# Rescheduling the last attention chunk: the expert threshold search, the top-score broadcast and the V projection across the tensor, vector and scalar engines

A Trainium2 kernel in raw Bass, reviewed for correctness before it was run.

## The reference

~~~python
import numpy as np
import jax
import jax.numpy as jnp
def _softmax(x, axis=-1):
    return jax.nn.softmax(x, axis=axis)
def _gelu(x):
    return jax.nn.gelu(x, approximate=True)
def _silu(x):
    return jax.nn.silu(x)
def _sigmoid(x):
    return jax.nn.sigmoid(x)
def _layernorm(x, axis=-1, eps=1e-05):
    m = jnp.mean(x, axis=axis, keepdims=True)
    v = jnp.var(x, axis=axis, keepdims=True)
    return (x - m) / jnp.sqrt(v + eps)
def _scatter_add(tgt, idx, src, axis=0):
    return tgt.at[idx].add(src)
def _segment_sum(src, seg, n):
    return jax.ops.segment_sum(src, seg, n)
kernel_name = 'mk_prb_d1_jaxref_r2_45f734'
def setup_inputs(seed: int=0):
    np.random.seed(seed)
    _w = jnp.asarray
    def _L0_attn_setup():
        import jax, jax.numpy as jnp
        import numpy as np
        NUM_HEADS = 16
        WINDOW = 64
        def _rel_pos_bias(rel_bias, window):
            coords = jnp.arange(window)
            rel = coords[:, None] - coords[None, :] + (window - 1)
            bias = rel_bias[rel]
            return jnp.transpose(bias, (2, 0, 1))
        key = jax.random.key(seed)
        ks = jax.random.split(key, 5)
        B, S, D = (8, 2048, 512)
        x = jax.random.normal(ks[0], (B, S, D), dtype=jnp.float32)
        qkv_w = jax.random.normal(ks[1], (D, 3 * D), dtype=jnp.float32) * (1.0 / np.sqrt(D))
        qkv_b = jnp.zeros((3 * D,), dtype=jnp.float32)
        proj_w = jax.random.normal(ks[2], (D, D), dtype=jnp.float32) * (1.0 / np.sqrt(D))
        proj_b = jnp.zeros((D,), dtype=jnp.float32)
        rel_bias = jax.random.normal(ks[3], (2 * WINDOW - 1, NUM_HEADS), dtype=jnp.float32) * 0.02
        return {'x': x, 'qkv_w': qkv_w, 'qkv_b': qkv_b, 'proj_w': proj_w, 'proj_b': proj_b, 'rel_bias': rel_bias}
    _L0_attn_in = _L0_attn_setup()
    def _L0_ffn_setup():
        import jax, jax.numpy as jnp
        import numpy as np
        B, T, C, H, E = (4, 1024, 512, 1024, 8)
        CAPACITY_FACTOR = 1.0
        key = jax.random.key(seed)
        ks = jax.random.split(key, 5)
        scale = 0.02
        return {'x': jax.random.normal(ks[0], (B, T, C), dtype=jnp.float32), 'Wg': jax.random.normal(ks[1], (E, C), dtype=jnp.float32) * scale, 'W1': jax.random.normal(ks[2], (E, H, C), dtype=jnp.float32) * scale, 'W2': jax.random.normal(ks[3], (E, C, H), dtype=jnp.float32) * scale, 'W3': jax.random.normal(ks[4], (E, H, C), dtype=jnp.float32) * scale}
    _L0_ffn_in = _L0_ffn_setup()
    _d = {'L0_attn_x': _L0_attn_in['x'], 'L0_attn_qkv_w': _L0_attn_in['qkv_w'], 'L0_attn_qkv_b': _L0_attn_in['qkv_b'], 'L0_attn_proj_w': _L0_attn_in['proj_w'], 'L0_attn_proj_b': _L0_attn_in['proj_b'], 'L0_attn_rel_bias': _L0_attn_in['rel_bias'], 'L0_ffn_Wg': _L0_ffn_in['Wg'], 'L0_ffn_W1': _L0_ffn_in['W1'], 'L0_ffn_W2': _L0_ffn_in['W2'], 'L0_ffn_W3': _L0_ffn_in['W3']}
    _x0 = _d['L0_attn_x']
    _d['L0_attn_x'] = jax.random.normal(jax.random.fold_in(jax.random.key(seed), 1), (2, 4096, 512), dtype=_x0.dtype)
    del _x0
    return _d
def reference(L0_attn_x, L0_attn_qkv_w, L0_attn_qkv_b, L0_attn_proj_w, L0_attn_proj_b, L0_attn_rel_bias, L0_ffn_Wg, L0_ffn_W1, L0_ffn_W2, L0_ffn_W3):
    def _L0_attn_ref(x, qkv_w, qkv_b, proj_w, proj_b, rel_bias):
        import jax, jax.numpy as jnp
        import numpy as np
        NUM_HEADS = 16
        WINDOW = 64
        def _rel_pos_bias(rel_bias, window):
            coords = jnp.arange(window)
            rel = coords[:, None] - coords[None, :] + (window - 1)
            bias = rel_bias[rel]
            return jnp.transpose(bias, (2, 0, 1))
        B, S, D = x.shape
        H, W = (NUM_HEADS, WINDOW)
        hd = D // H
        nW = S // W
        scale = 1.0 / np.sqrt(hd)
        xw = x.reshape(B, nW, W, D)
        qkv = xw @ qkv_w + qkv_b
        qkv = qkv.reshape(B, nW, W, 3, H, hd)
        q, k, v = (qkv[..., 0, :, :], qkv[..., 1, :, :], qkv[..., 2, :, :])
        attn = jnp.einsum('bnqhd,bnkhd->bnhqk', q, k) * scale
        attn = attn + _rel_pos_bias(rel_bias, W)[None, None]
        attn = jax.nn.softmax(attn, axis=-1)
        out = jnp.einsum('bnhqk,bnkhd->bnqhd', attn, v)
        out = out.reshape(B, S, D)
        return out @ proj_w + proj_b
    def _L0_ffn_ref(x, Wg, W1, W2, W3):
        import jax, jax.numpy as jnp
        import numpy as np
        B, T, C, H, E = (4, 1024, 512, 1024, 8)
        CAPACITY_FACTOR = 1.0
        b, t, c = x.shape
        e = Wg.shape[0]
        n = b * t
        capacity = max(1, int(CAPACITY_FACTOR * n / e))
        x_flat = x.reshape(n, c)
        scores = (x_flat @ Wg.T).T
        top_vals, token_idx = jax.lax.top_k(scores, capacity)
        token_w = jax.nn.softmax(top_vals, axis=-1)
        xg = x_flat[token_idx]
        h = jax.nn.silu(jnp.einsum('eic,ehc->eih', xg, W1)) * jnp.einsum('eic,ehc->eih', xg, W3)
        y = jnp.einsum('eih,ech->eic', h, W2) * token_w[..., None]
        out = jnp.zeros_like(x_flat).at[token_idx.reshape(-1)].add(y.reshape(-1, c))
        return out.reshape(b, t, c)
    x = L0_attn_x
    xn = _layernorm(x, axis=-1)
    x = x + _L0_attn_ref(xn, L0_attn_qkv_w, L0_attn_qkv_b, L0_attn_proj_w, L0_attn_proj_b, L0_attn_rel_bias) + _L0_ffn_ref(xn, L0_ffn_Wg, L0_ffn_W1, L0_ffn_W2, L0_ffn_W3)
    return x
_drawn_inputs = setup_inputs
def setup_inputs(seed=0):
    import zlib
    import numpy as np
    out = dict(_drawn_inputs(seed))
    spreads = {'L0_attn_qkv_b': (0.0, 0.1), 'L0_attn_proj_b': (0.0, 0.1)}
    factors = {'L0_attn_rel_bias': 27.386,
     'L0_ffn_Wg': 8.0,
     'L0_ffn_W1': 8.0,
     'L0_ffn_W2': 8.0,
     'L0_ffn_W3': 8.0}
    for name, (base, spread) in spreads.items():
        noise = np.random.default_rng([zlib.crc32(name.encode()), seed]).standard_normal(out[name].shape)
        drawn = base * np.exp(spread * noise) if base else spread * noise
        out[name] = jnp.asarray(drawn.astype(out[name].dtype))
    for name, factor in factors.items():
        out[name] = (out[name] * factor).astype(out[name].dtype)
    return out
~~~

## The kernel before

This version passed the check below.

Parts that the change does not touch are left out, as marked.

~~~python
from contextlib import ExitStack
import concourse.bass as bass
from concourse import mybir
from concourse.alu_op_type import AluOpType as ALU
ACT = mybir.ActivationFunctionType
AX = mybir.AxisListType
F32 = mybir.dt.float32
F32R = mybir.dt.float32r
BF16 = mybir.dt.bfloat16
I32 = mybir.dt.int32
U32 = mybir.dt.uint32
P = 128
N = 8192
C = 512
KC = C // P
T = 512
NCH = N // T
TT = T // P
W = 64
HD = 32
H = C // HD
G = 4
E = 8
F = 1024
FM = F // P
CAP = N // E
NT = N // P
NS = CAP // P
GATE_COLS = 32
HG = 8
GROUPS = NT // HG
SCALE = HD ** -0.5
EPS = 1e-5
# ... lines 34 to 37 left out
class Lists:
    def __init__(self, nc, ctx):
        def sb(name, shape, dt=F32):
            return ctx.enter_context(nc.sbuf_tensor(name, shape, dt))
        def sem(name):
            return ctx.enter_context(nc.semaphore(name))
# ... lines 44 to 60 left out
STEPS = 4
# ... lines 62 to 111 left out
def attention_block(nc, d, lists):
    ctx = ExitStack()
    with ctx:
        def sb(name, shape, dt=F32):
            return ctx.enter_context(nc.sbuf_tensor(name, shape, dt))
        def sem(name):
            return ctx.enter_context(nc.semaphore(name))
# ... lines 119 to 149 left out
        RAW = [x_res[:, 0:2, :].rearrange("p a b -> p (a b)"), x_res[:, 2:4, :].rearrange("p a b -> p (a b)"),
               pn_sb[:, :, :, :].rearrange("p t h k -> p (t h k)")]
        ps = ctx.enter_context(nc.psum_tensor("ps", [P, 8, 512], F32))
        QB, KB, SP, OT = 0, 1, 2, 4
        V_BANK, P_BANK, X_BANK, G_BANK = (5, 6, 7, 5), (6, 7, 5, 6), (7, 5, 6, QB), 5
        LAST_BANK = (6, 7, 6, 7)
        SEARCH, TOTAL, POS_T, WGT_T = 5, 6, KB, QB
# ... lines 157 to 306 left out
            pool.wait_ge(consts, 15)
            layernorm_rstd(0)
            pool.wait_ge(raw_lo, ALL_SPLIT)
            chunk(0, first=True)
            with pool.Fori(1, NCH - 1) as c:
                chunk(c)
            chunk(NCH - 1, last=True)
            softmax(G * NCH - 1)
            residual(NCH - 1)
            for j in range(2):
                pool.wait_ge(wgt_part_ready, j + 1)
                nc.gpsimd.tensor_tensor(lists.wgt[:, :, :], lists.wgt[:, :, :], lists.wgt_parts[:, :, :, j], ALU.subtract).then_inc(wgt_rest_ready, 1)
            pool.wait_ge(xn_ready, TT * NCH)
            pool.wait_ge(lists.idx_ready, 1)
            gather(nc, pool, lists, d["xn_rows"], 0, 0)
        @block.scalar
        def _(act):
            def split_hi(u):
                act.wait_ge(raw_in[u % 3], 16 * (u // 3 + 1))
                nc.scalar.activation(units[u][1], RAW[u % 3], ACT.Copy).then_inc(raw_hi, 1)
            def xt_hi_part(c):
                for k in range(KC):
                    act.wait_ge(xt_mm, KC * c + k + 1)
                    nc.scalar.activation(xt_hi[:, k, :], ps[:, X_BANK[k], :], ACT.Copy).then_inc(xt_hi_ready, 1)
            def step(s, g, c, scores, qk, pv, next_x, both=False):
                if qk:
                    act.wait_ge(q_mm, s + 1)
                    if scores:
                        act.wait_ge(s_mm, 2 * s)
                    nc.scalar.activation(q_sb[:, :], ps[:, QB, :], ACT.Identity, bias=qk_bias[:, g:g + 1]).then_inc(q_ready, 1)
                if pv:
                    act.wait_ge(pt_mm, 2 * (s - 2) + 2)
                    if not isinstance(s, int) or s >= 3:
                        act.wait_ge(o_mm, s - 2)
                    for out, src in diagonal_blocks(0):
                        i = nc.scalar.activation(out, src, ACT.Copy)
                    i.then_inc(pta_ready, 1)
                    if both:
                        for out, src in diagonal_blocks(1):
                            i = nc.scalar.activation(out, src, ACT.Copy)
                        i.then_inc(ptb_ready, 1)
                if scores:
                    act.wait_ge(sub_ready, s)
                    nc.scalar.activation(p_sb[:, :, :, :], s_sb[:, :, :, :], ACT.Exp).then_inc(exp_ready, 1)
                if qk:
                    act.wait_ge(k_mm, s + 1)
                    for h in range(4 if both else 2):
                        r = slice(HD * h, HD * (h + 1))
                        i = nc.scalar.activation(k_diag[r, :, h, :], ps[r, KB, :].rearrange("p (w k) -> p w k", k=W),
                                                 ACT.Identity, bias=qk_bias[r, G + g:G + g + 1])
                        if h == 1:
                            i.then_inc(ka_ready, 1)
                        if h == 3:
                            i.then_inc(kb_ready, 1)
                if next_x:
                    xt_hi_part(c + 1)
                if pv:
                    act.wait_ge(o_mm, s - 1)
                    m = (g + 2) % G
                    if m == 0 and not (isinstance(s, int) and s < 6):
                        act.wait_ge(p_mm, TT * (c if g == 2 else c + 1))
                    nc.scalar.activation(ot_hi[:, m, :], ps[:, OT, :], ACT.Copy).then_inc(o_hi_ready, 1)
            def chunk(c, first=False):
                for g in range(G):
                    s = G * c + g
                    step(s, g, c, scores=not (first and g == 0), qk=True, pv=not (first and g < 2), next_x=(g == 3))
            split_hi(0)
            split_hi(1)
            xt_hi_part(0)
            for u in range(2, ALL_SPLIT):
                split_hi(u)
            act.wait_ge(const_in, 96)
            act.wait_ge(consts, 15)
            chunk(0, first=True)
            with act.Fori(1, NCH - 1) as c:
                chunk(c)
            for g in range(G):
                step(G * (NCH - 1) + g, g, NCH - 1, scores=True, qk=True, pv=True, next_x=False, both=True)
                if g == 2:
                    act.wait_ge(top_ready, 1)
                    nc.scalar.activation(exps[:, :], gate_s[:, :], ACT.Exp, bias=top[:, 0:1]).then_inc(exps_ready, 1)
            step(G * NCH, 0, NCH, scores=True, qk=False, pv=True, next_x=False, both=True)
            step(G * NCH + 1, 1, NCH, scores=False, qk=False, pv=True, next_x=False, both=True)
            act.wait_ge(wgt_t_mm, 1)
            for e in range(E):
                i = nc.scalar.activation(lists.wgt[:, e, :].rearrange("p (c j) -> p c j", j=TT),
                                         ps[:, WGT_T, :].rearrange("p (j c e) -> p e c j", j=TT, e=E)[:, e], ACT.Copy)
            i.then_inc(wgt_copied, 1)
            act.wait_ge(wgt_copied, 1)
            for j in range(3):
                if j >= 1:
                    act.wait_ge(wgt_rest_ready, j)
                nc.scalar.activation(lists.wgt_parts[:, :, :, j], lists.wgt[:, :, :], ACT.Copy).then_inc(wgt_part_ready, 1)
        @block.tensor
        def _(pe):
            def xt(c):
                pe.wait_ge(xn_ready, TT * (c + 1))
                for k in range(KC):
                    if isinstance(c, int) and c == 1 and k == 0:
                        pe.wait_ge(v_ready, TT)
                    if k < 3 and (not isinstance(c, int) or c >= 2):
                        pe.wait_ge(out_ready, TT * (c - 2) + k + 2)
                    if k == 3 and (not isinstance(c, int) or c >= 1):
                        pe.wait_ge(q_ready, G * c)
                    for t in range(TT):
# ... lines 412 to 421 left out
            def scores(s):
# ... lines 423 to 428 left out
                for t in range(TT):
# ... lines 430 to 434 left out
                    if t % 2:
                        i.then_inc(s_mm, 1)
            def project_q(s, g):
                if not isinstance(s, int) or s >= 1:
                    pe.wait_ge(q_ready, s)
# ... lines 440 to 443 left out
            def project_k(s, g):
# ... lines 445 to 450 left out
                i.then_inc(k_mm, 1)
            def project_v(c, t, last=False):
                bank = (LAST_BANK if last else V_BANK)[t]
                if t == 0:
                    pe.wait_ge(gate_sb_ready, c + 1)
                if last and t >= 2:
                    pe.wait_ge(v_ready, TT * c + t - 1)
                elif t == 3:
# ... lines 459 to 463 left out
            def probs_t(s):
                pe.wait_ge(norm_ready, s + 1)
                if isinstance(s, int) and s == G * NCH - 1:
                    pe.wait_ge(pta_ready, s)
                    pe.wait_ge(ptb_ready, s)
                else:
                    pe.wait_ge(s_ready, 2 * s + 4)
                for t in range(TT):
# ... lines 472 to 474 left out
                    if t % 2:
                        i.then_inc(pt_mm, 1)
            def pv(s, m):
                pe.wait_ge(pta_ready, s + 1)
                pe.wait_ge(ptb_ready, s + 1)
# ... lines 480 to 487 left out
            def project_out(c, t, last=False):
                bank = (LAST_BANK if last else P_BANK)[t]
                if t == 0:
                    pe.wait_ge(o_ready, G * (c + 1))
                    if isinstance(c, int) and c == NCH - 1:
                        pe.wait_ge(out_ready, TT * c)
                    else:
                        pe.wait_ge(v_ready, TT * (c + 2))
                elif last and t >= 2:
                    pe.wait_ge(out_ready, TT * c + t - 1)
                elif t == 3:
# ... lines 499 to 503 left out
            def chunk(c, first=False):
# ... lines 505 to 511 left out
                pe.wait_ge(xt_ready, KC * (c + 1))
                project_q(s, 0)
                if not first:
                    probs_t(s - 2)
                project_k(s, 0)
                if not first:
                    pv(s - 2, 2)
                    gate(c)
                else:
                    pe.wait_ge(raw_lo, V_SPLIT)
                    project_v(c, 0)
                    project_v(c, 1)
                scores(s)
                project_q(s + 1, 1)
                if not first:
                    project_v(c, 0)
                    probs_t(s - 1)
                project_k(s + 1, 1)
                if not first:
                    pv(s - 1, 3)
                    project_v(c, 1)
                else:
                    pe.wait_ge(raw_lo, ALL_SPLIT)
                project_v(c, 2)
                project_v(c, 3)
                scores(s + 1)
                if not first:
                    for t in range(TT - 1):
                        project_out(c - 1, t)
                project_q(s + 2, 2)
                probs_t(s)
                project_k(s + 2, 2)
                pe.wait_ge(v_ready, TT * (c + 1))
                pv(s, 0)
                if not first:
                    project_out(c - 1, TT - 1)
                scores(s + 2)
                project_q(s + 3, 3)
                probs_t(s + 1)
                project_k(s + 3, 3)
                xt(c + 1)
                pv(s + 1, 1)
            def row_matmul(out, lhs, rhs):
                return nc.tensor.matmul(out, lhs, rhs, start=True, stop=True)
            def count(i):
                pe.wait_ge(part_counts, i + 1)
                row_matmul(ps[:, SEARCH, 0:3], same[:, :], cnt[:, :]).then_inc(count_mm, 1)
            def last_chunk():
                c, s = NCH - 1, G * (NCH - 1)
                scores(s - 1)
                gate(c)
                project_q(s, 0)
                probs_t(s - 2)
                project_k(s, 0)
                pv(s - 2, 2)
                scores(s)
                project_q(s + 1, 1)
                probs_t(s - 1)
                project_k(s + 1, 1)
                count(0)
                pe.wait_ge(top_rows, 1)
                nc.tensor.transpose(ps[0:1, SEARCH, P:2 * P], top[:, 0:1], ident[:, :]).then_inc(top_t_mm, 1)
                pv(s - 1, 3)
                count(1)
                pe.wait_ge(top_row_ready, 1)
                row_matmul(ps[:, SEARCH, P:P + 1], top_row[0:1, :], one[0:1, 0:1]).then_inc(top_mm, 1)
                for t in range(TT):
                    project_v(c, t, last=True)
                    count(2 + t)
                scores(s + 1)
                count(6)
                for t in range(TT):
                    project_out(c - 1, t, last=True)
                    count(7 + t)
                project_q(s + 2, 2)
                count(11)
                probs_t(s)
                project_k(s + 2, 2)
                count(12)
                pe.wait_ge(v_ready, TT * (c + 1))
                pv(s, 0)
                scores(s + 2)
                count(13)
                project_q(s + 3, 3)
                count(14)
                probs_t(s + 1)
                project_k(s + 3, 3)
                count(15)
                pv(s + 1, 1)
                scores(s + 3)
                pe.wait_ge(gt_eq_ready, 2)
                row_matmul(ps[:, SEARCH, 0:1], same[:, :], cnt[:, 0:1]).then_inc(room_mm, 1)
                row_matmul(ps[:, SEARCH, 1:2], earlier[:, :], cnt[:, 1:2]).then_inc(room_mm, 1)
                probs_t(s + 2)
                pv(s + 2, 2)
                pe.wait_ge(chosen_ready, 1)
                row_matmul(ps[:, SEARCH, 2:3], earlier[:, :], cnt[:, 2:3]).then_inc(base_mm, 1)
                pe.wait_ge(ka_ready, G * NCH)
                pe.wait_ge(kb_ready, G * NCH)
                pe.wait_ge(pos_ready, 1)
                for t in range(TT):
                    i = nc.tensor.transpose(ps[:, POS_T, P * t:P * (t + 1)], pos[:, P * t:P * (t + 1)], ident[:, :])
                i.then_inc(pos_t_mm, 1)
                probs_t(s + 3)
                pe.wait_ge(total_part, 1)
                pe.wait_ge(out_ready, TT * c)
                row_matmul(ps[:, TOTAL, 0:1], same[:, :], esum[:, :]).then_inc(total_mm, 1)
                pv(s + 3, 3)
                pe.wait_ge(wgt_ready, 1)
                for t in range(TT):
                    i = nc.tensor.transpose(ps[:, WGT_T, P * t:P * (t + 1)], exps[:, P * t:P * (t + 1)], ident[:, :])
                i.then_inc(wgt_t_mm, 1)
                for t in range(TT):
                    project_out(c, t, last=True)
                    if t == 1:
                        for g in range(GROUPS):
                            compact(nc, pe, lists, ps[:, SEARCH, :], 0, g)
            pe.wait_ge(consts, 15)
            xt(0)
            chunk(0, first=True)
            with pe.Fori(1, NCH - 1) as c:
                chunk(c)
            last_chunk()
        @block.vector
        def _(dve):
            def split_lo(u):
                _, hi, lo = units[u]
                dve.wait_ge(raw_hi, u + 1)
                nc.vector.tensor_tensor(lo, RAW[u % 3], hi.bitcast(F32), ALU.subtract).then_inc(raw_lo, 1)
            def layernorm_stats(c):
                if isinstance(c, int) and c == 0:
                    dve.wait_ge(x_first_in, 16)
                else:
                    dve.wait_ge(x_loaded, 16 * (c + 1))
                for t in range(TT):
                    if isinstance(c, int) and c == 0 and t == 2:
                        dve.wait_ge(x_loaded, 16)
                    i = nc.vector.bn_stats(stats[:, t, :], x_in[:, t, :])
# ... lines 650 to 670 left out
            def gate_rows(c):
# ... lines 672 to 674 left out
                nc.vector.tensor_copy(g_sb[:, :], ps[:, G_BANK, :]).then_inc(gate_sb_ready, 1)
            def scale_and_bias(s, m):
                for b in range(2):
                    dve.wait_ge(s_mm, 2 * s + b + 1)
                    if b == 0 and (not isinstance(s, int) or s >= 1):
                        dve.wait_ge(exp_ready, s)
                    nc.vector.scalar_tensor_tensor(
# ... lines 682 to 686 left out
                nc.vector.tensor_reduce(s_max[:, :], s_sb[:, :, :, :].rearrange("p t h k -> p (t h) k"), AX.X, ALU.max).then_inc(max_ready, 1)
            def normaliser(s):
                dve.wait_ge(exp_ready, s + 1)
                nc.vector.tensor_reduce(s_sum[:, :], p_sb[:, :, :, :].rearrange("p t h k -> p (t h) k"), AX.X, ALU.add).then_inc(sum_ready, 1)
# ... lines 691 to 694 left out
            def finish_rows(c, t, last=False):
                if t == 0:
                    dve.wait_ge(res_ready, c + 1)
                dve.wait_ge(p_mm, TT * c + t + 1)
                nc.vector.tensor_tensor(x_res[:, t, :], ps[:, (LAST_BANK if last else P_BANK)[t], :], x_res[:, t, :],
                                        ALU.add).then_inc(out_ready, 1)
            def probs_t_part(s):
# ... lines 702 to 706 left out
                i.then_inc(ptb_ready, 1)
            def k_part(s, g):
                dve.wait_ge(k_mm, s + 1)
                for h in (2, 3):
# ... lines 711 to 713 left out
                i.then_inc(kb_ready, 1)
            def v_part(c, t, last=False):
                if t == 0 and (not isinstance(c, int) or c >= 1):
                    dve.wait_ge(o_mm, G * c)
                dve.wait_ge(v_mm, TT * c + t + 1)
                nc.vector.tensor_tensor(v_sb[:, t, :], ps[:, (LAST_BANK if last else V_BANK)[t], :], v_bias[:, :],
                                        ALU.add).then_inc(v_ready, 1)
            def o_lo_part(s, m):
                dve.wait_ge(o_hi_ready, s + 1)
                nc.vector.tensor_tensor(ot_lo[:, m, :], ps[:, OT, :], ot_hi[:, m, :].bitcast(F32), ALU.subtract).then_inc(o_ready, 1)
            def chunk(c, first=False):
                s = G * c
                if not first:
                    scale_and_bias(s - 1, 3)
                    probs_t_part(s - 2)
                    normaliser(s - 1)
                k_part(s, 0)
                if first:
                    v_part(c, 0)
                    v_part(c, 1)
                else:
                    o_lo_part(s - 2, 2)
                    gate_rows(c)
                layernorm_stats(c + 1)
                scale_and_bias(s, 0)
                if not first:
                    probs_t_part(s - 1)
                normaliser(s)
                k_part(s + 1, 1)
                layernorm_apply(c + 1)
                if not first:
                    o_lo_part(s - 1, 3)
                for t in range(2 if first else 0, TT):
                    v_part(c, t)
                scale_and_bias(s + 1, 1)
                if not first:
                    for t in range(TT - 1):
                        finish_rows(c - 1, t)
                probs_t_part(s)
                normaliser(s + 1)
                k_part(s + 2, 2)
                o_lo_part(s, 0)
                if not first:
                    finish_rows(c - 1, TT - 1)
                scale_and_bias(s + 2, 2)
                probs_t_part(s + 1)
                normaliser(s + 2)
                k_part(s + 3, 3)
                xt_lo_part(c + 1)
                o_lo_part(s + 1, 1)
            steps = [0]
            def then(i):
                steps[0] += 1
                i.then_inc(select_step, 1)
                dve.wait_ge(select_step, steps[0])
            v = nc.vector
            def threshold_float():
                then(v.tensor_scalar(flip[:, :], cand[:, :], 31, 0x7FFFFFFF, ALU.arith_shift_right, ALU.bitwise_and))
                then(v.scalar_tensor_tensor(thr[:, :], cand[:, :], -1, flip[:, :], ALU.bitwise_xor, ALU.bitwise_xor))
            def take_bits(i):
                dve.wait_ge(count_mm, i + 1)
                then(v.tensor_scalar(reach[:, :], ps[:, SEARCH, 0:3], float(CAP), 0.0, ALU.is_ge, ALU.add, accum_out=kept[:, :]))
                then(v.tensor_copy(kept_i[:, :], kept[:, :]))
                then(v.scalar_tensor_tensor(key[:, :], kept_i[:, :], 30 - 2 * i, key[:, :], ALU.logical_shift_left, ALU.bitwise_or))
            def search(i):
                if i > 0:
                    take_bits(i - 1)
                then(v.scalar_tensor_tensor(cand[:, :], pattern[:, :], 30 - 2 * i, key[:, 0:1].to_broadcast([P, 3]),
                                            ALU.logical_shift_left, ALU.bitwise_or))
                threshold_float()
                for j in range(3):
                    n = v.tensor_scalar(hits[:, j, :], gate_s[:, :], thr[:, j:j + 1].bitcast(F32), 0.0, ALU.is_ge, ALU.add,
                                        accum_out=cnt[:, j:j + 1])
                n.then_inc(part_counts, 1)
            def last_chunk():
                c, s = NCH - 1, G * (NCH - 1)
                scale_and_bias(s - 1, 3)
                gate_rows(c)
                normaliser(s - 1)
                o_lo_part(s - 2, 2)
                scale_and_bias(s, 0)
                dve.wait_ge(scores_in, 128)
                then(v.tensor_tensor(gate_s[:, :], gate_s[:, :], above[:, :], ALU.add))
                then(v.tensor_tensor(ties[:, :], ties[:, :], upto[:, :], ALU.add))
                then(v.tensor_tensor(gate_s[:, :], gate_s[:, :], ties[:, :], ALU.add))
                v.tensor_reduce(top[:, :], gate_s[:, :], AX.X, ALU.max).then_inc(top_rows, 1)
                search(0)
                normaliser(s)
                dve.wait_ge(top_t_mm, 1)
                then(v.tensor_reduce(top_e[0:1, :], ps[0:1, SEARCH, P:2 * P].rearrange("p (c e) -> p e c", e=E), AX.X, ALU.max))
                v.tensor_copy(top_row[0:1, :].rearrange("p (c e) -> p c e", e=E),
                              top_e[0:1, :].unsqueeze(1).to_broadcast([1, NCH, E])).then_inc(top_row_ready, 1)
                search(1)
                o_lo_part(s - 1, 3)
                dve.wait_ge(top_mm, 1)
                v.tensor_scalar(top[:, :], ps[:, SEARCH, P:P + 1], -1.0, None, ALU.mult).then_inc(top_ready, 1)
                search(2)
                for t in range(TT):
                    v_part(c, t, last=True)
                    search(3 + t)
                scale_and_bias(s + 1, 1)
                search(7)
                for t in range(TT):
                    finish_rows(c - 1, t, last=True)
                    search(8 + t)
                search(12)
                normaliser(s + 1)
                search(13)
                o_lo_part(s, 0)
                search(14)
                scale_and_bias(s + 2, 2)
                search(15)
                normaliser(s + 2)
                take_bits(15)
                then(v.tensor_copy(cand[:, :], key[:, 0:1].to_broadcast([P, 3])))
                threshold_float()
                bound = thr[:, 0:1].bitcast(F32)
                v.tensor_scalar(above[:, :], gate_s[:, :], bound, 0.0, ALU.is_gt, ALU.add, accum_out=cnt[:, 0:1]).then_inc(gt_eq_ready, 1)
                v.tensor_scalar(ties[:, :], gate_s[:, :], bound, 0.0, ALU.is_equal, ALU.add, accum_out=cnt[:, 1:2]).then_inc(gt_eq_ready, 1)
                o_lo_part(s + 1, 1)
                scale_and_bias(s + 3, 3)
                dve.wait_ge(gt_eq_ready, 2)
                then(v.tensor_tensor_scan(upto[:, :], ones_row[:, :], ties[:, :], 0.0, ALU.mult, ALU.add))
                dve.wait_ge(room_mm, 2)
                then(v.tensor_scalar(room[:, 0:1], ps[:, SEARCH, 0:1], -1.0, float(CAP), ALU.mult, ALU.add))
                then(v.tensor_tensor(room[:, 1:2], room[:, 0:1], ps[:, SEARCH, 1:2], ALU.subtract))
                then(v.scalar_tensor_tensor(ties[:, :], upto[:, :], room[:, 1:2], ties[:, :], ALU.is_le, ALU.mult))
                v.scalar_tensor_tensor(above[:, :], above[:, :], 1.0, ties[:, :], ALU.mult, ALU.add,
                                       accum_out=cnt[:, 2:3]).then_inc(chosen_ready, 1)
                normaliser(s + 3)
                dve.wait_ge(chosen_ready, 1)
                then(v.tensor_tensor_scan(upto[:, :], ones_row[:, :], above[:, :], 0.0, ALU.mult, ALU.add))
                dve.wait_ge(base_mm, 1)
                then(v.tensor_scalar(room[:, 0:1], ps[:, SEARCH, 2:3], -1.0 - N, None, ALU.add))
                then(v.scalar_tensor_tensor(upto[:, :], upto[:, :], room[:, 0:1], above[:, :], ALU.add, ALU.mult))
                v.tensor_scalar(pos[:, :], upto[:, :], float(N), None, ALU.add).then_inc(pos_ready, 1)
                dve.wait_ge(exps_ready, 1)
                v.scalar_tensor_tensor(exps[:, :], exps[:, :], 1.0, above[:, :], ALU.mult, ALU.mult,
                                       accum_out=esum[:, :]).then_inc(total_part, 1)
                o_lo_part(s + 2, 2)
                by_expert = "p (j c e) -> p e c j"
                dve.wait_ge(pos_t_mm, 1)
                then(v.tensor_copy(pos_i[:, :], ps[:, POS_T, :]))
                then(v.tensor_scalar(part_i[:, :], pos_i[:, :], P - 1, None, ALU.bitwise_and))
                def to_experts(out, flat):
                    for e in range(E):
                        n = v.tensor_copy(out[:, e, :].rearrange("p (c j) -> p c j", j=TT),
                                          flat.rearrange(by_expert, j=TT, e=E)[:, e])
                    return n
                then(to_experts(lists.slot_b, part_i[:, :]))
                dve.wait_ge(total_mm, 1)
                dve.wait_ge(total_part, 1)
                then(v.tensor_copy(room[:, 1:2], ps[:, TOTAL, 0:1]))
                then(v.reciprocal(room[:, 1:2], room[:, 1:2]))
                v.tensor_scalar(exps[:, :], exps[:, :], room[:, 1:2], None, ALU.mult).then_inc(wgt_ready, 1)
                then(v.tensor_scalar(part_i[:, :], pos_i[:, :], 7, None, ALU.logical_shift_right))
                then(to_experts(lists.slot_a, part_i[:, :]))
                dve.wait_ge(xn_stored, 16 * NCH)
                dve.wait_ge(xt_mm, KC * NCH)
                slots_one_hot(nc, dve, lists, 0, 0)
                o_lo_part(s + 3, 3)
                slots_one_hot(nc, dve, lists, 0, 1)
                places_one_hot(nc, dve, lists, 0)
# ... lines 877 to 906 left out
def expert_block(nc, d, lists):
    ctx = ExitStack()
    with ctx:
        def sb(name, shape, dt=F32):
            return ctx.enter_context(nc.sbuf_tensor(name, shape, dt))
        def sem(name):
            return ctx.enter_context(nc.semaphore(name))
        HALVES = 2
# ... lines 915 to 921 left out
        ps = ctx.enter_context(nc.psum_tensor("ps_e", [P, 8, 512], F32))
        DOWN, LISTS = 4, 7
# ... lines 924 to 929 left out
        UNITS = FM + FM // 2
# ... lines 931 to 935 left out
        AHEAD = UNITS - FM
# ... lines 937 to 939 left out
        def _(sp):
            def load_unit(e, u):
                n = UNITS * e + u
                if not isinstance(n, int) or n >= 2:
                    sp.wait_ge(w_ready, n - 1)
                src = d["w13"][e, u] if u < FM else d["w2"][e, u - FM]
                sp.dma_start(raw[u % 2], src).then_inc(w_in[u % 2], 16)
            for u in range(2, UNITS):
# ... lines 948 to 952 left out
        def _(pool):
# ... lines 954 to 957 left out
            def scatter(q, par, tile0):
                for t in range(TT):
                    pool.wait_ge(y_ready, TT * q + t + 1)
                    if t == 0 and (not isinstance(q, int) or q >= 1):
                        pool.wait_ge(scattered, 16 * TT * q)
                    pool.nop(nofuse=True)
# ... lines 964 to 985 left out
        def _(act):
            def split_hi(e, u):
                n = UNITS * e + u
                act.wait_ge(w_in[u % 2], 16 * (UNITS // 2 * e + u // 2 + 1))
                if not isinstance(e, int) or e >= 1:
                    if u < FM:
                        act.wait_ge(up3_mm, FM * (HALVES * e - 1) + u + 1)
                    else:
                        act.wait_ge(y_mm, TT * HALVES * e)
                nc.scalar.activation(unit_views(u)[0], raw[u % 2], ACT.Copy).then_inc(w_hi_ready, 1)
# ... lines 996 to 999 left out
            def half(e, q, hf, par, splits, last=False):
                for m in range(FM):
# ... lines 1002 to 1007 left out
                    if not isinstance(q, int) or q >= 1:
                        if m < FM - 1:
                            act.wait_ge(down_mm, (FM - 1) * (q - 1) + m + 1)
                        else:
                            act.wait_ge(y_mm, TT * q)
                    nc.scalar.activation(h_hi[:, m, :], hm[:, m % 2, :], ACT.Copy).then_inc(h_hi_ready, 1)
# ... lines 1014 to 1017 left out
                for t in range(TT):
                    act.wait_ge(y_mm, TT * q + t + 1)
                    if t == 0 and isinstance(q, int) and q == 0:
                        act.wait_ge(lists.out_stored, 16 * NCH)
                    elif t == 0:
# ... lines 1023 to 1025 left out
            def expert(e, par, first=False, last=False):
                q = HALVES * e
                half(e, q, 0, par, first_splits(0) if first else [(e, FM + i) for i in range(FM // 2)])
                half(e, q + 1, 1, par, [] if last else [(e + 1, i) for i in range(FM)], last=last)
            split_hi(0, 0)
            xgt_hi_part(0)
# ... lines 1032 to 1041 left out
        def _(pe):
            def xgt(q):
                pe.wait_ge(lists.xg_in, 16 * TT * (q + 1))
                for k in range(KC):
                    if k % 2 == 0 and (not isinstance(q, int) or q >= 1):
                        pe.wait_ge(hm_ready, FM * q - 1 + k // 2)
                    for t in range(TT):
                        i = nc.tensor.transpose(ps[:, k, P * t:P * (t + 1)], xg[:, t, P * k:P * (k + 1)], ident[:, :])
                    i.then_inc(xgt_mm, 1)
            def up(q, e, first_half, next_list=False):
                pe.wait_ge(xgt_ready, KC * (q + 1))
                for m in range(FM):
# ... lines 1054 to 1057 left out
                    for j, s in ((0, up1_mm), (1, up3_mm)):
# ... lines 1059 to 1061 left out
                        i.then_inc(s, 1)
                        if next_list and j == 0:
                            if m == 0 and (not isinstance(q, int) or q >= 1):
                                pe.wait_ge(y_ready, TT * q)
                            compact(nc, pe, lists, ps[:, LISTS, :], e + 1, m)
            def down(q, e, first_half, next_list=False, tiles=(range(TT),)):
# ... lines 1068 to 1071 left out
                for some in tiles:
                    for k in range(FM):
                        pe.wait_ge(h_ready, FM * q + k + 1)
                        if first_half and k % 2 == 0:
                            pe.wait_ge(w_ready, UNITS * e + FM + k // 2 + 1)
                        for t in some:
# ... lines 1078 to 1084 left out
            def expert(e, last=False):
# ... lines 1086 to 1090 left out
                if not last:
                    xgt(q + 2)
                down(q + 1, e, False, tiles=((0, 1), (2, 3)) if last else (range(TT),))
            xgt(0)
            expert(0)
# ... lines 1096 to 1099 left out
        def _(dve):
# ... lines 1101 to 1110 left out
            def half(q, splits, lists_of=None, first=False):
# ... lines 1112 to 1115 left out
                for m in range(FM):
                    n = FM * q + m
                    if lists_of is not None:
                        if m == 0 and not first:
                            slots_one_hot(nc, dve, lists, lists_of, 0)
                        if m == 0 and first:
                            pass
                        elif m < GROUPS - 1:
                            slots_one_hot(nc, dve, lists, lists_of, m + 1)
                        else:
                            take_sums(nc, dve, lists, ps[:, LISTS, :], lists_of)
                    dve.wait_ge(silu_ready, n + 1)
# ... lines 1128 to 1132 left out
            def expert(e, par, first=False, last=False, second_next=True):
                q = HALVES * e
                half(q, first_splits(0) if first else [(e, FM + i) for i in range(FM // 2)], lists_of=None if last else e + 1, first=first)
                if not last:
                    expert_list(nc, dve, lists, e + 1, 1 - par, scattered)
                xgt_lo_part(q + 1)
                if second_next:
                    places_one_hot(nc, dve, lists, e + 2)
                    weights_one_hot(nc, dve, lists, e + 2)
                half(q + 1, [] if last else [(e + 1, i) for i in range(FM)])
                if not last:
                    xgt_lo_part(q + 2)
# ... lines 1145 to 1155 left out
def build_kernel(nc, x, wqk, wv, wp, wg, rel, qkb, vb, pb, same, earlier, w13, w2, out):
    ctx = ExitStack()
    with ctx:
        lists = Lists(nc, ctx)
        xn = nc.dram_tensor("xn_rows", [N, C], F32, kind="Internal").ap()
        gate = nc.dram_tensor("gate_rows", [4, P, T], F32, kind="Internal").ap()
# ... lines 1162 to 1167 left out
def kernel(L0_attn_x, L0_attn_qkv_w, L0_attn_qkv_b, L0_attn_proj_w, L0_attn_proj_b, L0_attn_rel_bias,
# ... lines 1169 to 1199 left out
    args = [nc.dram_tensor(name, a.shape, mybir.dt.from_np(a.dtype), kind="ExternalInput").ap()
            for name, a in arrays.items()]
    args.append(nc.dram_tensor("out_rows", (N, C), F32, kind="ExternalOutput").ap())
# ... lines 1203 to 1206 left out
~~~

## The change

The change shortens the last attention chunk, in which the per-expert top-k threshold search is interleaved with the remaining attention work. The half of `k_diag` for the chunk's first step moves from the scalar engine to the vector engine. The first search rounds start earlier, the maximum-score exchange is spread between them, and `project_v(c, 0)` is brought forward, so that most `count(i)` and `search(i)` round trips are covered by attention work on the other engine.

~~~diff
--- before.py
+++ after.py
@@ -349,9 +349,9 @@
                     act.wait_ge(sub_ready, s)
                     nc.scalar.activation(p_sb[:, :, :, :], s_sb[:, :, :, :], ACT.Exp).then_inc(exp_ready, 1)
                 if qk:
                     act.wait_ge(k_mm, s + 1)
-                    for h in range(4 if both else 2):
+                    for h in range(4 if both and g > 0 else 2):
                         r = slice(HD * h, HD * (h + 1))
                         i = nc.scalar.activation(k_diag[r, :, h, :], ps[r, KB, :].rearrange("p (w k) -> p w k", k=W),
                                                  ACT.Identity, bias=qk_bias[r, G + g:G + g + 1])
                         if h == 1:
@@ -571,34 +571,39 @@
                 count(0)
                 pe.wait_ge(top_rows, 1)
                 nc.tensor.transpose(ps[0:1, SEARCH, P:2 * P], top[:, 0:1], ident[:, :]).then_inc(top_t_mm, 1)
                 pv(s - 1, 3)
+                project_v(c, 0, last=True)
                 count(1)
                 pe.wait_ge(top_row_ready, 1)
                 row_matmul(ps[:, SEARCH, P:P + 1], top_row[0:1, :], one[0:1, 0:1]).then_inc(top_mm, 1)
-                for t in range(TT):
-                    project_v(c, t, last=True)
-                    count(2 + t)
+                project_v(c, 1, last=True)
+                count(2)
+                project_v(c, 2, last=True)
+                count(3)
+                project_v(c, 3, last=True)
+                count(4)
                 scores(s + 1)
-                count(6)
+                count(5)
                 for t in range(TT):
                     project_out(c - 1, t, last=True)
-                    count(7 + t)
+                    count(6 + t)
                 project_q(s + 2, 2)
-                count(11)
+                count(10)
                 probs_t(s)
                 project_k(s + 2, 2)
-                count(12)
+                count(11)
                 pe.wait_ge(v_ready, TT * (c + 1))
                 pv(s, 0)
                 scores(s + 2)
+                count(12)
+                project_q(s + 3, 3)
                 count(13)
-                project_q(s + 3, 3)
-                count(14)
                 probs_t(s + 1)
                 project_k(s + 3, 3)
+                count(14)
+                pv(s + 1, 1)
                 count(15)
-                pv(s + 1, 1)
                 scores(s + 3)
                 pe.wait_ge(gt_eq_ready, 2)
                 row_matmul(ps[:, SEARCH, 0:1], same[:, :], cnt[:, 0:1]).then_inc(room_mm, 1)
                 row_matmul(ps[:, SEARCH, 1:2], earlier[:, :], cnt[:, 1:2]).then_inc(room_mm, 1)
@@ -788,43 +793,46 @@
             def last_chunk():
                 c, s = NCH - 1, G * (NCH - 1)
                 scale_and_bias(s - 1, 3)
                 gate_rows(c)
+                k_part(s, 0)
                 normaliser(s - 1)
                 o_lo_part(s - 2, 2)
-                scale_and_bias(s, 0)
                 dve.wait_ge(scores_in, 128)
                 then(v.tensor_tensor(gate_s[:, :], gate_s[:, :], above[:, :], ALU.add))
                 then(v.tensor_tensor(ties[:, :], ties[:, :], upto[:, :], ALU.add))
                 then(v.tensor_tensor(gate_s[:, :], gate_s[:, :], ties[:, :], ALU.add))
+                scale_and_bias(s, 0)
+                search(0)
                 v.tensor_reduce(top[:, :], gate_s[:, :], AX.X, ALU.max).then_inc(top_rows, 1)
-                search(0)
                 normaliser(s)
+                search(1)
+                o_lo_part(s - 1, 3)
                 dve.wait_ge(top_t_mm, 1)
                 then(v.tensor_reduce(top_e[0:1, :], ps[0:1, SEARCH, P:2 * P].rearrange("p (c e) -> p e c", e=E), AX.X, ALU.max))
                 v.tensor_copy(top_row[0:1, :].rearrange("p (c e) -> p c e", e=E),
                               top_e[0:1, :].unsqueeze(1).to_broadcast([1, NCH, E])).then_inc(top_row_ready, 1)
-                search(1)
-                o_lo_part(s - 1, 3)
+                v_part(c, 0, last=True)
+                search(2)
                 dve.wait_ge(top_mm, 1)
                 v.tensor_scalar(top[:, :], ps[:, SEARCH, P:P + 1], -1.0, None, ALU.mult).then_inc(top_ready, 1)
-                search(2)
-                for t in range(TT):
+                for t in range(1, TT):
                     v_part(c, t, last=True)
-                    search(3 + t)
+                    search(2 + t)
                 scale_and_bias(s + 1, 1)
-                search(7)
+                search(6)
                 for t in range(TT):
                     finish_rows(c - 1, t, last=True)
-                    search(8 + t)
+                    search(7 + t)
+                search(11)
+                normaliser(s + 1)
                 search(12)
-                normaliser(s + 1)
+                o_lo_part(s, 0)
+                scale_and_bias(s + 2, 2)
                 search(13)
-                o_lo_part(s, 0)
                 search(14)
-                scale_and_bias(s + 2, 2)
+                normaliser(s + 2)
                 search(15)
-                normaliser(s + 2)
                 take_bits(15)
                 then(v.tensor_copy(cand[:, :], key[:, 0:1].to_broadcast([P, 3])))
                 threshold_float()
                 bound = thr[:, 0:1].bitcast(F32)
~~~

## The check

The check is the build for the chip, then a run in the instruction-level simulator with its race detector on. The run must end, and the outputs must be finite and agree with the reference within bounds. The ways it can end:

A. it passes
B. a data race: two accesses to the same memory (SBUF, PSUM or DRAM) that nothing orders, a PSUM bank conflict among them
C. a semaphore race: a wait that different increments can meet, or an increment or clear that is not ordered with a wait and can change what the wait sees
D. deadlock or hang: instructions wait on each other for ever, whether the build finds the cycle, the simulator stops, or the run times out
E. NaN or inf turns up in an output or on the way
F. wrong values: finite, but they differ from the reference by more than the check allows
G. a read of memory that was never written or still holds another tile's data, or an access out of bounds
H. the build refuses the kernel: no space, an operand or instruction that the hardware rules do not allow, or a check of the builder such as low-precision accumulation
I. the chip stops the program with an error

## The review, before the run

**k split.** For step 60 the scalar engine now stops at h = 1 (`4 if both and g > 0 else 2`), and `k_part(s, 0)` supplies h = 2, 3 and the 61st `kb_ready`.
- `scale_and_bias(s - 1, 3)` has already waited for `s_mm` 120, so `scores(59)` no longer reads `k_diag`.
- The scalar engine's next `kb_ready` needs `k_mm` 62. The visible structure puts that after the tensor engine's use of the 61st, so the two incrementers cannot swap.
- The scalar and vector engines read bank KB in different quadrants, as ordinary chunks do. Safe.

**Counts and deadlock.** Sixteen `count(i)` still face sixteen `search(i)`.
- Before `count(1)` the tensor engine needs only `search(0)`, `top_rows` and attention work. `search(1)` needs only `count(0)`.
- `project_v(c, 2)` needs `v_ready` 61, given by `v_part(c, 0)`, which precedes `search(2)`.
- `count(6+t)` pairs with `search(6+t)`, and `finish_rows` follows its `project_out`.
- `probs_t(s + 1)` needs `scale_and_bias(s + 2, 2)`, which precedes `search(13)`.
- `count(15)` needs `search(15)`, which needs only `count(14)` and `normaliser(s + 2)`. No cycle found.
- `scale_and_bias(s, 0)` now sits behind `scores_in`. That is harmless unless the hidden loads depend on it, which is unlikely.

**V banks and v_sb.** `project_v(c, 0)` uses bank 6 after `gate_sb_ready` 16. `v_part(c, 0)` waits for `o_mm` 60, so `pv(s - 1, 3)` has finished reading `v_sb`. Safe.

**SBUF search state.** `cnt` is rewritten only after `take_bits` has seen `count_mm`. `top` is overwritten only after `top_t_mm`. Safe.

**SEARCH, PSUM bank 5.** This place deserves the least trust. Counts live in columns 0:3 and the top-score exchange in columns 128:256, but both are in one bank. The Trainium skill's PSUM page says that different engines accessing one bank and quadrant together collide even on disjoint columns, so the semaphores must order by bank.

The old order did this. The vector engine waited for `top_t_mm` and read `top_e` before `search(1)`. It then waited for `top_mm` and read `top` before `search(2)`. Each `part_counts` therefore released the tensor engine only after every read of bank 5. The new order breaks this in four places:

1. The tensor engine runs `count(0)`, then the transpose into `ps[0:1, SEARCH, P:2 * P]`. `search(1)` now runs before `dve.wait_ge(top_t_mm, 1)`. Its `take_bits(0)` waits only for `count_mm` 1, then reads `ps[:, SEARCH, 0:3]`. Nothing orders that read against the transpose. `normaliser(s)` waits for `exp_ready` 61, which depends on `probs_t(s - 1)`, earlier than the transpose, so it gives no edge.
2. `search(1)` raises `part_counts` to 2 before `top_e` is read from bank 5. `count(1)` waits only for that value, so it can write columns 0:3 during the read. `top_row_ready` is waited for only after `count(1)`.
3. After `count(1)` the tensor engine writes `ps[:, SEARCH, P:P + 1]`. `search(2)` now precedes `dve.wait_ge(top_mm, 1)`, so `take_bits(1)` reads the bank after `count_mm` 2 with no edge to that write.
4. `search(2)` raises `part_counts` to 3 before `top` is read from column P, so `count(2)` may write during that read.

`normaliser(s)`, `v_part(c, 0)` and the inserted `project_v` calls probably separate these pairs in time, but duration is not a semaphore edge. The bytes are disjoint, so values would likely be right. The failure would be an unordered matmul write against a vector read in one bank.

**Numerics.** The arithmetic and search rounds are unchanged. Clearing written-bits with `start=True` does not erase neighbouring columns, and nothing accumulates there during the search.

Chances: A 14%, B 77%, C 2%, D 4%, E 0.5%, F 1%, G 0.5%, H 0.5%, I 0.5%.

Forecast: B

## The result

The version failed with a data race.

~~~text
PsumBankConflict: PSUM bank conflict (core 0): DVE READ(ps) and the earlier PE WRITE(ps) both use PSUM bank 5, partitions 0-31, and nothing orders them: the earlier instruction is PE instruction #5666 and engine DVE is only synchronized with PE instructions through #5665. Two engines may not access one 2048-byte PSUM bank within the same 32-partition quadrant at the same time, reads included and whether or not their bytes overlap (here partitions 0-0 on PE and 0-127 on DVE): the bank is one single-ported RAM per partition and the hardware does not arbitrate. On trn2 the NEFF runs to completion and NRT reports TRAINIUM_NC_ERROR_TYPE_PSUM_COLLISION (NRT_EXEC_COMPLETED_WITH_ERR, code 1004), a colliding read can return corrupted data and a colliding Activation or DVE write is mostly dropped; measured for every pairing of a PE write, an Activation read or write and a DVE read or write in one block, clean across quadrants and across banks. Order the two with a semaphore wait, or put them on different banks. (neuron-cc's scheduler fences such pairs, in a pass concourse does not run; Tile serializes the accesses to each PSUM bank.)
Prior Instruction I-1594 :  PE Matmult wait:S[top_rows]>=1 out=[dt.float32@ps_set+2688:[[4096, 1], [1, 128]]] in=[dt.float32@ident_set:[[128, 128], [1, 128]], dt.float32@top_set:[[1, 128], [1, 1]]] start_tensor_calc=True stop_tensor_calc=True is_transpose=True tile_size=(128, 32) tile_position=(0, 0)  update:S[top_t_mm]++1
Current Instruction I-2535 : DVE TensorScalarPtr wait:S[count_mm]>=1 out=[dt.float32@reach_set:[[3, 128], [1, 3]], dt.float32@kept_set:[[1, 128], [1, 1]]] in=[dt.float32@ps_set+2560:[[4096, 128], [1, 3]], 1024, 0] op0=AluOpType.is_ge reverse0=False op1=AluOpType.add reverse1=False apply_transpose=False is_tensor_scalar_addr=False is_scalar_tensor_tensor=False is_tensor_tensor_scan=False negate_second_output=False  update:S[select_step]++1
~~~

## The repair

A later version passed the same check. Against the failing version:

~~~diff
--- before.py
+++ after.py
@@ -799,28 +799,28 @@
                 o_lo_part(s - 2, 2)
                 dve.wait_ge(scores_in, 128)
                 then(v.tensor_tensor(gate_s[:, :], gate_s[:, :], above[:, :], ALU.add))
                 then(v.tensor_tensor(ties[:, :], ties[:, :], upto[:, :], ALU.add))
                 then(v.tensor_tensor(gate_s[:, :], gate_s[:, :], ties[:, :], ALU.add))
                 scale_and_bias(s, 0)
                 search(0)
                 v.tensor_reduce(top[:, :], gate_s[:, :], AX.X, ALU.max).then_inc(top_rows, 1)
                 normaliser(s)
-                search(1)
-                o_lo_part(s - 1, 3)
                 dve.wait_ge(top_t_mm, 1)
                 then(v.tensor_reduce(top_e[0:1, :], ps[0:1, SEARCH, P:2 * P].rearrange("p (c e) -> p e c", e=E), AX.X, ALU.max))
                 v.tensor_copy(top_row[0:1, :].rearrange("p (c e) -> p c e", e=E),
                               top_e[0:1, :].unsqueeze(1).to_broadcast([1, NCH, E])).then_inc(top_row_ready, 1)
+                search(1)
+                o_lo_part(s - 1, 3)
                 v_part(c, 0, last=True)
-                search(2)
                 dve.wait_ge(top_mm, 1)
                 v.tensor_scalar(top[:, :], ps[:, SEARCH, P:P + 1], -1.0, None, ALU.mult).then_inc(top_ready, 1)
+                search(2)
                 for t in range(1, TT):
                     v_part(c, t, last=True)
                     search(2 + t)
                 scale_and_bias(s + 1, 1)
                 search(6)
                 for t in range(TT):
                     finish_rows(c - 1, t, last=True)
                     search(7 + t)
                 search(11)
~~~

## Which parts matter

Each of these was run through the same check:

- only the part of the repair at lines 808 to 809 (from `search(1)`) of the failing version: deadlocked ("DeadlockException: Deadlock detected! / simulate(): machine quiescent with 53 timeline(s) still parked — deadlock: /   core 0 I-1628: parked on DeviceAcquire { device: Engine { engine: PE, component: WAIT_STAGE }, role: OTHER, parts: DeviceParts { mask: 65535, mode: 0 } }")
- only the part of the repair at lines 814 to 818 (from `v_part(c, 0, last=True)`) of the failing version: failed with a data race, as before

## Why

The tool's pair is the transpose into bank 5 and the first read of the counts.

On the tensor engine, `last_chunk` runs `count(0)`, `pe.wait_ge(top_rows, 1)`, then `nc.tensor.transpose(ps[0:1, SEARCH, P:2 * P], ...)`, which raises `top_t_mm`. `SEARCH` is bank 5, which starts at element 5 × 512 = 2560. The transpose therefore starts at 2560 + 128 = 2688, the `ps_set+2688` of I-1594, on partition 0.

On the vector engine, the changed order is `search(0)`, the `top` reduction, `normaliser(s)`, `search(1)`, and only later `dve.wait_ge(top_t_mm, 1)`. `search(1)` begins with `take_bits(0)`, which waits for `count_mm` 1 and reads `ps[:, SEARCH, 0:3]`. That is I-2535: `wait:S[count_mm]>=1`, `ps_set+2560`, three elements.

`count_mm` 1 comes from `count(0)`, which stands before the transpose. The wait therefore covers the tensor engine up to `count(0)` and not the transpose, which fits the message's #5665 against #5666. The bytes differ, but the bank and the quadrant 0-31 are the same. `top_rows` orders the vector engine before the transpose, not the transpose before the read.

The repair moves `search(1)` behind `dve.wait_ge(top_t_mm, 1)`, the `top_e` reduction and the `top_row` copy. `take_bits(0)` then has a semaphore edge from the transpose. The same move puts the `top_e` read ahead of the `part_counts` increment that releases `count(1)`. Moving `search(2)` behind `dve.wait_ge(top_mm, 1)` and the `top` read gives the same two orders for `ps[:, SEARCH, P:P + 1]`: the write before `take_bits(1)`, and the read before `count(2)`. These are real waits, so the repair cures the race rather than silencing the check.

The part runs need care, because each applies half of a move.

- Lines 808 to 809 alone delete `search(1)` and `o_lo_part(s - 1, 3)` without putting them back. In tensor engine order, `count(1)` follows `project_v(c, 0, last=True)` and waits for `part_counts` 2. In vector engine order, `search(2)` is now the next search after `search(0)`, and its `take_bits(1)` waits for `count_mm` 2 before any further `part_counts` increment. `count(1)` waits for `search(2)` and `search(2)` waits for `count(1)`. The tool names a parked tensor engine instruction but no source line; the cycle is read from the code.
- Lines 814 to 818 alone leave the early `search(1)` in place and add a second one. `take_bits(0)` still runs before the `top_t_mm` wait, so a data race remains.

Both halves are thus needed as edited. The runs do not show that moving `search(2)` is needed: moving `search(1)` alone as a whole was not run. By the code, that would leave the `top_mm` pairs unordered. The runs also do not separate out `o_lo_part(s - 1, 3)`, which works on bank 4 and merely moved along with `search(1)`.

The rest of the change is not a fault in itself, since the passing version keeps it: `k_part(s, 0)`, the range `4 if both and g > 0 else 2`, the earlier `project_v(c, 0, last=True)`, the renumbered counts and the later search moves.

## On a chip

Yes, if the two accesses overlap in time: the Trainium skill's PSUM page says a tensor engine write and a vector engine read of one bank and quadrant raise a collision error even on disjoint columns, and the read may return wrong data. A corrupted count could put wrong bits into `key`, so the wrong tokens could be selected. Whether they would overlap here, with `normaliser(s)` between the `top_rows` increment and the read on the vector engine, is not shown.

## The review in hindsight

The forecast was right, and item 1 of the review names exactly the pair that the tool reported. The deciding step was to order bank 5 by bank instead of by column, and then to ask which tensor engine instruction `count_mm` 1 vouches for: `count(0)`, not the transpose behind it.

Checking `normaliser(s)` for an accidental edge also mattered. `exp_ready` 61 leads back through the scalar engine's wait for `pt_mm` 120 to `probs_t(s - 1)`, which stands before the transpose, so that route gives no order.

Items 2 to 4 follow from the code and the repair orders all of them, but no run reported them by name. Two of the places the review called safe, the `k_diag` split and the earlier V projection, stay in the version that passed.

## What to carry to other kernels

When small results of several exchanges share one PSUM bank, order every pair of engines by bank and quadrant, not by columns. A wait on a semaphore covers at most its producer and what is known to complete before that producer, not the next instruction on that engine that writes the same bank. When moving a read or a release past a wait, list which accesses that wait ordered by standing ahead of them, and check that each still has an edge.
